# Rework of the `steps` phase: softplus by an additive correction, a four-deep ring for the B/C rows, and work re-split over ScalarE, VectorE and GpSimd

A Trainium2 kernel in raw Bass, reviewed for correctness before it was run.

## The reference

~~~python
import numpy as np
import jax
import jax.numpy as jnp
def _softmax(x, axis=-1):
    return jax.nn.softmax(x, axis=axis)
def _gelu(x):
    return jax.nn.gelu(x, approximate=True)
def _silu(x):
    return jax.nn.silu(x)
def _sigmoid(x):
    return jax.nn.sigmoid(x)
def _layernorm(x, axis=-1, eps=1e-05):
    m = jnp.mean(x, axis=axis, keepdims=True)
    v = jnp.var(x, axis=axis, keepdims=True)
    return (x - m) / jnp.sqrt(v + eps)
def _scatter_add(tgt, idx, src, axis=0):
    return tgt.at[idx].add(src)
def _segment_sum(src, seg, n):
    return jax.ops.segment_sum(src, seg, n)
kernel_name = 'mk_macaron_d1_jaxref_r8_0c67c9'
def setup_inputs(seed: int=0):
    np.random.seed(seed)
    _w = jnp.asarray
    def _L0_attn_setup():
        import jax, jax.numpy as jnp
        import numpy as np
        BATCH, L, DM, N, R = (2, 256, 128, 16, 64)
        DT_MIN, DT_MAX = (0.001, 0.1)
        key = jax.random.key(seed)
        ks = jax.random.split(key, 6)
        x = jax.random.normal(ks[0], (BATCH, L, DM), jnp.float32)
        W_in = jax.random.normal(ks[1], (DM, 2 * N), jnp.float32) / np.sqrt(DM)
        b_in = jnp.zeros((2 * N,), jnp.float32)
        W_dt1 = jax.random.normal(ks[2], (DM, R), jnp.float32) / np.sqrt(DM)
        b_dt1 = jnp.zeros((R,), jnp.float32)
        dt_std = R ** (-0.5)
        W_dt2 = jax.random.uniform(ks[3], (R, DM), jnp.float32, minval=-dt_std, maxval=dt_std)
        u = jax.random.uniform(ks[4], (DM,), jnp.float32)
        dt0 = jnp.exp(u * (np.log(DT_MAX) - np.log(DT_MIN)) + np.log(DT_MIN))
        b_dt2 = dt0 + jnp.log(-jnp.expm1(-dt0))
        A_row = -(1.0 + jnp.arange(N, dtype=jnp.float32))
        A = jnp.tile(A_row[None, None, None, :], (1, 1, DM, 1))
        D = jnp.ones((DM,), jnp.float32)
        return {'x': x, 'W_in': W_in, 'b_in': b_in, 'W_dt1': W_dt1, 'b_dt1': b_dt1, 'W_dt2': W_dt2, 'b_dt2': b_dt2, 'A': A, 'D': D}
    _L0_attn_in = _L0_attn_setup()
    def _L0_ffn_setup():
        import jax, jax.numpy as jnp
        import numpy as np
        B, T, D = (1, 128, 128)
        E, S, H = (8, 2, 512)
        key = jax.random.key(seed)
        kx, kg, k1, k2, k3 = jax.random.split(key, 5)
        X = jax.random.normal(kx, (B, T, D), jnp.float32)
        Wg = jax.random.normal(kg, (D, E), jnp.float32) * 0.02
        bg = jnp.zeros((E,), jnp.float32)
        W1 = jax.random.normal(k1, (E, D, H), jnp.float32) * 0.02
        W3 = jax.random.normal(k3, (E, D, H), jnp.float32) * 0.02
        W2 = jax.random.normal(k2, (E, H, D), jnp.float32) * 0.02
        return {'X': X, 'Wg': Wg, 'bg': bg, 'W1': W1, 'W2': W2, 'W3': W3}
    _L0_ffn_in = _L0_ffn_setup()
    _d = {'L0_attn_x': _L0_attn_in['x'], 'L0_attn_W_in': _L0_attn_in['W_in'], 'L0_attn_b_in': _L0_attn_in['b_in'], 'L0_attn_W_dt1': _L0_attn_in['W_dt1'], 'L0_attn_b_dt1': _L0_attn_in['b_dt1'], 'L0_attn_W_dt2': _L0_attn_in['W_dt2'], 'L0_attn_b_dt2': _L0_attn_in['b_dt2'], 'L0_attn_A': _L0_attn_in['A'], 'L0_attn_D': _L0_attn_in['D'], 'L0_ffn_Wg': _L0_ffn_in['Wg'], 'L0_ffn_bg': _L0_ffn_in['bg'], 'L0_ffn_W1': _L0_ffn_in['W1'], 'L0_ffn_W2': _L0_ffn_in['W2'], 'L0_ffn_W3': _L0_ffn_in['W3']}
    _x0 = _d['L0_attn_x']
    _d['L0_attn_x'] = jax.random.normal(jax.random.fold_in(jax.random.key(seed), 1), (4, 1024, 128), dtype=_x0.dtype)
    del _x0
    return _d
def reference(L0_attn_x, L0_attn_W_in, L0_attn_b_in, L0_attn_W_dt1, L0_attn_b_dt1, L0_attn_W_dt2, L0_attn_b_dt2, L0_attn_A, L0_attn_D, L0_ffn_Wg, L0_ffn_bg, L0_ffn_W1, L0_ffn_W2, L0_ffn_W3):
    def _L0_attn_ref(x, W_in, b_in, W_dt1, b_dt1, W_dt2, b_dt2, A, D):
        import jax, jax.numpy as jnp
        import numpy as np
        BATCH, L, DM, N, R = (2, 256, 128, 16, 64)
        DT_MIN, DT_MAX = (0.001, 0.1)
        BC = x @ W_in + b_in
        Bm, Cm = (BC[..., :N], BC[..., N:])
        dt = jax.nn.softplus((x @ W_dt1 + b_dt1) @ W_dt2 + b_dt2)
        dt = jnp.clip(dt, 1e-07, 1000000.0)
        tmp = A * dt[..., None]
        A_bar = jnp.exp(tmp)
        B_barX = jnp.expm1(tmp) / tmp * dt[..., None] * Bm[:, :, None, :] * x[..., None]
        def combine(e1, e2):
            a1, b1 = e1
            a2, b2 = e2
            return (a1 * a2, a2 * b1 + b2)
        _, h = jax.lax.associative_scan(combine, (A_bar, B_barX), axis=1)
        return jnp.sum(h * Cm[:, :, None, :], axis=-1) + D * x
    def _L0_ffn_ref(X, Wg, bg, W1, W2, W3):
        import jax, jax.numpy as jnp
        import numpy as np
        B, T, D = (1, 128, 128)
        E, S, H = (8, 2, 512)
        logits = jnp.einsum('btd,de->bte', X, Wg) + bg
        topv, topi = jax.lax.top_k(logits, S)
        w = jax.nn.softmax(topv, axis=-1)
        xs = X[:, :, None, :] * w[..., None]
        out = X
        for e in range(E):
            h = jax.nn.silu(jnp.einsum('btsd,dh->btsh', xs, W1[e])) * jnp.einsum('btsd,dh->btsh', xs, W3[e])
            y = jnp.einsum('btsh,hd->btsd', h, W2[e])
            mask = (topi == e)[..., None]
            out = out + jnp.where(mask, y, 0.0).sum(axis=2)
        return out
    x = L0_attn_x
    x = x + 0.5 * _L0_ffn_ref(_layernorm(x, axis=-1), L0_ffn_Wg, L0_ffn_bg, L0_ffn_W1, L0_ffn_W2, L0_ffn_W3)
    x = x + _L0_attn_ref(_layernorm(x, axis=-1), L0_attn_W_in, L0_attn_b_in, L0_attn_W_dt1, L0_attn_b_dt1, L0_attn_W_dt2, L0_attn_b_dt2, L0_attn_A, L0_attn_D)
    x = x + 0.5 * _L0_ffn_ref(_layernorm(x, axis=-1), L0_ffn_Wg, L0_ffn_bg, L0_ffn_W1, L0_ffn_W2, L0_ffn_W3)
    return x
_drawn_inputs = setup_inputs
def setup_inputs(seed=0):
    import zlib
    import numpy as np
    out = dict(_drawn_inputs(seed))
    spreads = {'L0_attn_b_in': (0.0, 0.8),
     'L0_attn_b_dt1': (0.0, 2.0),
     'L0_attn_D': (1.0, 0.2),
     'L0_ffn_bg': (0.0, 0.8)}
    factors = {'L0_ffn_Wg': 8.0, 'L0_ffn_W1': 8.0, 'L0_ffn_W2': 8.0, 'L0_ffn_W3': 8.0}
    for name, (base, spread) in spreads.items():
        noise = np.random.default_rng([zlib.crc32(name.encode()), seed]).standard_normal(out[name].shape)
        drawn = base * np.exp(spread * noise) if base else spread * noise
        out[name] = jnp.asarray(drawn.astype(out[name].dtype))
    for name, factor in factors.items():
        out[name] = (out[name] * factor).astype(out[name].dtype)
    return out
~~~

## The kernel before

This version passed the check below.

Parts that the change does not touch are left out, as marked.

~~~python
import concourse.bass as bass
from concourse import mybir
from contextlib import ExitStack
F32 = mybir.dt.float32
I32 = mybir.dt.int32
BF16 = mybir.dt.bfloat16
ALU = mybir.AluOpType
ACT = mybir.ActivationFunctionType
AX = mybir.AxisListType
P = 128
D = 128
SEQS, L = 4, 1024
T = SEQS * L
NT = T // P
TS = L // P
N = 16
R = 64
E, H = 8, 512
HC = H // P
S = 2
KT = S * T // P + E
BANK = 512
QN = T // BANK
EPS = 1e-5
BIG = 3.0e38
TINY = 1e-30
DT_MIN, DT_MAX = 1e-7, 1e6
def linker(dve, W):
    def link(ins):
        W["own_steps"] += 1
# ... lines 31 to 33 left out
def macaron(nc, x, W_in, b_in, W_dt1, b_dt1, W_dt2, b_dt2, A, Dp, Wg, bg, W1, W2, W3, out):
    xn_dram = nc.dram_tensor("xn_dram", (T, D), F32).ap()
    y_dram = nc.dram_tensor("y_dram", (S * T + KT * P, D), F32).ap()
    with ExitStack() as whole:
        def sb(name, shape, dt=F32):
            return whole.enter_context(nc.sbuf_tensor(name, shape, dt))
        X = sb("X", [P, NT, D])
        XN = sb("XN", [P, NT, D])
        XT = sb("XT", [D, T])
# ... lines 43 to 66 left out
        own_step = whole.enter_context(nc.semaphore("own_step"))
        own_steps = 0
        W = dict(locals())
        load_and_constants(nc, W)
        for layer in range(2):
            normalise(nc, W, f"n{layer}")
            with ExitStack() as ffn:
                def tb(name, shape, dt=F32):
                    return ffn.enter_context(nc.sbuf_tensor(f"{name}_{layer}", shape, dt))
# ... lines 76 to 82 left out
            if layer == 0:
                normalise(nc, W, "nm")
                with nc.sbuf_tensor("DT", [D, T], F32) as DT, nc.sbuf_tensor("BC3", [3 * 2 * N, T], BF16) as BC3:
# ... lines 86 to 88 left out
def load_and_constants(nc, W):
    with ExitStack() as c:
        loaded = c.enter_context(nc.semaphore("loaded"))
        made = c.enter_context(nc.semaphore("made"))
# ... lines 93 to 112 left out
        @block.gpsimd
        def _(pool):
            nc.gpsimd.memset(W["ident"][:, :], 0.0).then_inc(made, 1)
            nc.gpsimd.memset(W["before"][:, :], 1.0).then_inc(made, 1)
            nc.gpsimd.memset(W["ones"][:, :], 1.0)
            nc.gpsimd.memset(W["pick"][:, :, :], 0.0).then_inc(made, 1)
            for g in range(3):
                pool.wait_ge(made, 3 + g)
                rows = W["pick"][g * 2 * N:(g + 1) * 2 * N, :, :]
                nc.gpsimd.affine_select(out=rows, in_=rows, compare_op=ALU.not_equal, fill=1.0, base=0,
                                        pattern=[[-1, 2 * N], [0, P]], channel_multiplier=1).then_inc(made, 1)
            pool.wait_ge(made, 6)
            nc.gpsimd.affine_select(out=W["ident"][:, :], in_=W["ident"][:, :], compare_op=ALU.not_equal,
                                    fill=1.0, base=0, pattern=[[-1, P]], channel_multiplier=1)
# ... lines 127 to 146 left out
def normalise(nc, W, tag):
    X, XN, XT, ident = W["X"], W["XN"], W["XT"], W["ident"]
    with ExitStack() as c:
        sq = c.enter_context(nc.sbuf_tensor(f"sq_{tag}", [P, NT, D], F32))
        mean = c.enter_context(nc.sbuf_tensor(f"mean_{tag}", [P, NT], F32))
        var = c.enter_context(nc.sbuf_tensor(f"var_{tag}", [P, NT], F32))
        rstd = c.enter_context(nc.sbuf_tensor(f"rstd_{tag}", [P, NT], F32))
        psT = [c.enter_context(nc.psum_tensor(f"psT{j}_{tag}", [P, BANK], F32)) for j in range(4)]
        sem = lambda n: c.enter_context(nc.semaphore(f"{n}_{tag}"))
# ... lines 156 to 161 left out
        def _(dve):
            link = linker(dve, W)
            for b in range(SEQS):
# ... lines 165 to 167 left out
                nc.vector.tensor_tensor(seq(XN, b), seq(X, b),
                                        mean[:, cols].unsqueeze(2).to_broadcast([P, TS, D]),
                                        ALU.subtract).then_inc(centred, 1)
            for b in range(SEQS):
                cols = slice(TS * b, TS * (b + 1))
                dve.wait_ge(squared, b + 1)
                link(nc.vector.reduce_sum(var[:, cols], seq(sq, b), axis=AX.X))
                nc.vector.tensor_scalar(var[:, cols], var[:, cols], 1.0 / D, EPS, ALU.mult,
                                        ALU.add).then_inc(var_ready, 1)
            for b in range(SEQS):
                cols = slice(TS * b, TS * (b + 1))
                dve.wait_ge(sd_ready, b + 1)
                link(nc.vector.reciprocal(rstd[:, cols], rstd[:, cols]))
                nc.vector.tensor_tensor(seq(XN, b), seq(XN, b),
                                        rstd[:, cols].unsqueeze(2).to_broadcast([P, TS, D]),
                                        ALU.mult).then_inc(xn_ready, 1)
        @block.scalar
        def _(act):
# ... lines 186 to 197 left out
        def _(pe):
            per = BANK // P
            for q in range(QN):
# ... lines 201 to 203 left out
                for j in range(per):
                    last = nc.tensor.transpose(psT[q % 4][:, j * P:(j + 1) * P], XN[:, q * per + j, :],
                                               ident[:, :])
                last.then_inc(turned, 1)
        @block.sync
        def _(sp):
# ... lines 210 to 216 left out
def route(nc, W, layer):
    XT, ids, rev = W["XT"], W["ids"], W["rev"]
    CH = 8
    NCH = S * NT // CH
    with ExitStack() as c:
        tb = lambda n, shape, dt=F32: c.enter_context(nc.sbuf_tensor(f"{n}_{layer}", shape, dt))
# ... lines 223 to 245 left out
        psL = c.enter_context(nc.psum_tensor(f"psL_{layer}", [P, BANK], F32))
        psA = c.enter_context(nc.psum_tensor(f"psA_{layer}", [P, BANK], F32))
        psB = c.enter_context(nc.psum_tensor(f"psB_{layer}", [P, BANK], F32))
        psR = c.enter_context(nc.psum_tensor(f"psR_{layer}", [P, BANK], F32))
        sem = lambda n: c.enter_context(nc.semaphore(f"{n}_{layer}"))
# ... lines 251 to 254 left out
        def _(pe):
            for i in range(NT):
                last = nc.tensor.matmul(psL[:, i * E:(i + 1) * E], XT[:, i * P:(i + 1) * P], W["Wgs"][:, :],
                                        start=True, stop=True)
            last.then_inc(logits, 1)
            pe.wait_ge(chosen_ready, 1)
            flat = chosen[:, :, :].rearrange("p e i -> p (e i)")
            nc.tensor.matmul(psA[:, 0:E * NT], W["before"][:, :], flat, start=True, stop=True)
            nc.tensor.matmul(psB[:, 0:E * NT], W["ones"][:, :], flat, start=True, stop=True).then_inc(ranked, 1)
            for ch in range(NCH):
                pe.wait_ge(hot, ch + 1)
                for j in range(CH):
                    last = nc.tensor.matmul(psR[:, 0:2 * KT], ohR[:, ch % 2, j, :],
                                            ohK[:, ch % 2, j, :, :].rearrange("p a k -> p (a k)"),
                                            start=(ch == 0 and j == 0), stop=(ch == NCH - 1 and j == CH - 1))
                last.then_inc(used, 1)
        @block.scalar
        def _(act):
# ... lines 273 to 275 left out
        def _(dve):
# ... lines 277 to 293 left out
            v.tensor_tensor(chosen[:, :, :].rearrange("p e i -> p i e"), oh[0][:, :, :], oh[1][:, :, :],
                            ALU.add).then_inc(chosen_ready, 1)
            v.tensor_tensor(m[1][:, :], m[1][:, :], m[0][:, :], ALU.subtract).then_inc(gap, 1)
            dve.wait_ge(expd, 1)
            link(v.tensor_scalar(mq[:, :], m[1][:, :], 1.0, None, ALU.add))
# ... lines 299 to 303 left out
            link(v.tensor_tensor_scan(flat(inc), flat(W["notfirst"]), flat(tot), 0.0, ALU.mult, ALU.add))
            link(v.tensor_tensor(flat(pos), flat(inc), flat(tot), ALU.subtract))
            link(v.tensor_tensor(flat(pos), flat(pos), psA[:, 0:E * NT], ALU.add))
            link(v.tensor_scalar(cnt[:, :], inc[:, :, NT - 1], float(P - 1), None, ALU.add))
            link(v.tensor_single_scalar(cnt[:, :], cnt[:, :], 7, ALU.arith_shift_right))
            link(v.tensor_copy(tiles[:, :], cnt[:, :]))
            link(v.tensor_tensor_scan(tend[:, :], W["ones"][:, 0:E], tiles[:, :], 0.0, ALU.mult, ALU.add))
            link(v.tensor_tensor(toff[:, :], tend[:, :], tiles[:, :], ALU.subtract))
            link(v.tensor_scalar(toff[:, :], toff[:, :], float(P), None, ALU.mult))
            link(v.tensor_tensor(pos[:, :, :], pos[:, :, :],
                                 toff[:, :].unsqueeze(2).to_broadcast([P, E, NT]), ALU.add))
            for s in range(S):
                link(v.tensor_tensor(tmp[:, :, :], oh[s][:, :, :],
                                     pos[:, :, :].rearrange("p e i -> p i e"), ALU.mult))
                link(v.reduce_sum(ppos[:, s, :], tmp[:, :, :], axis=AX.X))
            link(v.tensor_copy(pint[:, :, :], ppos[:, :, :]))
            link(v.tensor_single_scalar(pint[:, :, :], pint[:, :, :], 7, ALU.arith_shift_right))
            link(v.tensor_copy(pk[:, :, :], pint[:, :, :]))
            link(v.scalar_tensor_tensor(pr[:, :, :], pk[:, :, :], -float(P), ppos[:, :, :], ALU.mult, ALU.add))
            for ch in range(NCH):
                s, i0 = ch // (NT // CH), ch % (NT // CH) * CH
# ... lines 325 to 331 left out
                link(v.tensor_tensor(o[:, :, 1, :], iK, col(pk).to_broadcast([P, CH, KT]), ALU.is_equal))
                link(v.tensor_tensor(o[:, :, 0, :], o[:, :, 1, :], col(ids).to_broadcast([P, CH, KT]), ALU.mult))
                v.tensor_tensor(o[:, :, 1, :], o[:, :, 1, :], col(w).to_broadcast([P, CH, KT]),
                                ALU.mult).then_inc(hot, 1)
            link(v.tensor_tensor(past[:, :, :], W["iotaK"][:, :].unsqueeze(2).to_broadcast([P, KT, E]),
                                 tend[:, :].unsqueeze(1).to_broadcast([P, KT, E]), ALU.is_ge))
            link(v.reduce_sum(nexp[:, :], past[:, :, :], axis=AX.X))
            v.tensor_scalar(W["expertW"][:, :], nexp[:, :], float(E - 1), None, ALU.min)
            dve.wait_ge(used, NCH)
            v.tensor_copy(W["wpos"][:, :], psR[:, KT:2 * KT])
            link(v.scalar_tensor_tensor(vrow[:, :], psR[:, 0:KT], 0.0, W["padrow"][:, :], ALU.is_equal, ALU.mult))
            link(v.scalar_tensor_tensor(W["rowY"][:, :], psR[:, 0:KT], -1.0, vrow[:, :], ALU.add, ALU.add))
            link(v.tensor_single_scalar(W["rowG"][:, :], W["rowY"][:, :], T - 1, ALU.bitwise_and))
def experts(nc, W, layer):
    J = 8
    LAG = 2
    AHEAD = 2
    rowG, rowY, wpos, expertW = W["rowG"], W["rowY"], W["wpos"], W["expertW"]
    with ExitStack() as c:
        tb = lambda n, shape, dt=F32: c.enter_context(nc.sbuf_tensor(f"{n}_{layer}", shape, dt))
        ps = lambda n: c.enter_context(nc.psum_tensor(f"{n}_{layer}", [P, BANK], F32))
        sem = lambda n: c.enter_context(nc.semaphore(f"{n}_{layer}"))
# ... lines 354 to 362 left out
        psX, psH = ps("psX"), ps("psH")
        passed = sem("passed")
        psG = [ps(f"psG{j}") for j in range(2)]
        psU = [ps(f"psU{j}") for j in range(2)]
        psY = [ps(f"psY{j}") for j in range(2)]
        gathered = [sem(f"gathered{j}") for j in range(J)]
        scattered = [sem(f"scattered{j}") for j in range(J)]
        gcol, ycol, weighted, x_turned, x_copied, up_g, up_u, silu_ready, hid_ready, h_turned, h_copied, \
            y_ready, y_copied = map(sem, ("gcol ycol weighted x_turned x_copied up_g up_u silu_ready hid_ready "
                                          "h_turned h_copied y_ready y_copied").split())
        block = c.enter_context(nc.Block())
        def column(t, k):
# ... lines 375 to 379 left out
        def wait(eng, sem_, k, back):
            if not isinstance(k, int) or k - back >= 0:
                eng.wait_ge(sem_, k - back + 1)
        @block.gpsimd
        def _(pool):
            def gather(k, j):
                wait(pool, weighted, k, J)
                nc.gpsimd.tensor_copy(colG[j][:, :], column(rowG, k)).then_inc(gcol, 1)
                pool.wait_ge(gcol, k + 1)
                pool.sem_inc(passed, 1)
                nc.gpsimd.indirect_dma_start(
                    xg[j][:, :], None, W["xn_dram"], bass.IndirectOffsetOnAxis(ap=colG[j][:, :], axis=0)
                ).then_inc(gathered[j], 16)
            def scatter(k, j):
                wait(pool, y_copied, k, 0)
                nc.gpsimd.tensor_copy(colY[j][:, :], column(rowY, k)).then_inc(ycol, 1)
                pool.wait_ge(ycol, k + 1)
                pool.sem_inc(passed, 1)
                nc.gpsimd.indirect_dma_start(
                    W["y_dram"], bass.IndirectOffsetOnAxis(ap=colY[j][:, :], axis=0), yb[j][:, :], None
                ).then_inc(scattered[j], 16)
            def step(k, j):
# ... lines 402 to 404 left out
            for k in range(J):
                step(k, k)
            turns(pool, step, 1, KT // J)
            for k in range(KT - J, KT):
                scatter(k, k % J)
            for j in range(J):
                pool.wait_ge(scattered[j], 16 * (KT // J))
        @block.vector
        def _(dve):
            def weigh(k, j, turn):
                dve.wait_ge(gathered[j], turn * 16 + 16)
                wait(dve, x_turned, k, 2)
                nc.vector.tensor_scalar(xw[j % 2][:, :], xg[j][:, :], column(wpos, k), None,
                                        ALU.mult).then_inc(weighted, 1)
            def multiply(k, j):
                wait(dve, silu_ready, k, 0)
                wait(dve, up_u, k, 0)
                wait(dve, h_turned, k, 2)
                nc.vector.tensor_tensor(hid[j % 2][:, :], sg[j % 2][:, :], psU[j % 2][:, :],
                                        ALU.mult).then_inc(hid_ready, 1)
            def take_y(k, j, turn):
                wait(dve, y_ready, k, 0)
# ... lines 427 to 449 left out
        def _(act):
# ... lines 451 to 475 left out
            for k in range(KT - J, KT + 1):
                step(k, k)
        @block.tensor
        def _(pe):
            def turn_x(k, j):
                wait(pe, weighted, k, 0)
                wait(pe, x_copied, k, 1)
                nc.tensor.transpose(psX[:, 0:P], xw[j % 2][:, :], W["ident"][:, :]).then_inc(x_turned, 1)
            def up(k, j):
                e = pe.value_load(expertW[0:1, bass.ds(k, 1)], min_val=0, max_val=E - 1)
                wait(pe, x_copied, k, 0)
                wait(pe, silu_ready, k, 2)
                nc.tensor.matmul(psG[j % 2][:, :], xT[j % 2][:, :], W["W1s"][:, bass.ds(e * H, H)],
                                 start=True, stop=True).then_inc(up_g, 1)
                wait(pe, hid_ready, k, 2)
                nc.tensor.matmul(psU[j % 2][:, :], xT[j % 2][:, :], W["W3s"][:, bass.ds(e * H, H)],
                                 start=True, stop=True).then_inc(up_u, 1)
            def turn_h(k, j):
                wait(pe, hid_ready, k, 0)
                wait(pe, h_copied, k, 1)
                for q in range(HC):
                    last = nc.tensor.transpose(psH[:, q * P:(q + 1) * P], hid[j % 2][:, q * P:(q + 1) * P],
                                               W["ident"][:, :])
                last.then_inc(h_turned, 1)
            def down(k, j):
                e = pe.value_load(expertW[0:1, bass.ds(k, 1)], min_val=0, max_val=E - 1)
                wait(pe, h_copied, k, 0)
                wait(pe, y_copied, k, 2)
                for q in range(HC):
                    last = nc.tensor.matmul(psY[j % 2][:, 0:D], hT[j % 2][:, q * P:(q + 1) * P],
                                            W["W2s"][:, bass.ds(e * (HC * D) + q * D, D)],
                                            start=(q == 0), stop=(q == HC - 1))
                last.then_inc(y_ready, 1)
            def step(k, j):
                inside = not isinstance(k, int)
# ... lines 511 to 513 left out
                    turn_x(k + AHEAD, j)
                if inside or 1 <= k <= KT:
                    turn_h(k - 1, j + 1)
                if inside or k >= LAG:
                    down(k - LAG, j)
            turn_x(0, 0)
            turn_x(1, 1)
            for k in range(J):
                step(k, k)
            turns(pe, step, 1, KT // J - 1)
            for k in range(KT - J, KT + LAG):
                step(k, k)
def combine(nc, W, layer):
    X, XN = W["X"], W["XN"]
    with ExitStack() as c:
        ya = c.enter_context(nc.sbuf_tensor(f"ya_{layer}", [P, S, NT, D], F32))
        sem = lambda n: c.enter_context(nc.semaphore(f"{n}_{layer}"))
        came = [sem(f"came{b}") for b in range(SEQS)]
        summed, sent = sem("summed"), sem("sent")
        block = c.enter_context(nc.Block())
        @block.sync
        def _(sp):
            rows = W["y_dram"][0:S * T, :].rearrange("(s i p) d -> p s i d", s=S, p=P)
            for b in range(SEQS):
                for s in range(S):
                    sp.dma_start(ya[:, s, TS * b:TS * (b + 1), :], rows[:, s, TS * b:TS * (b + 1), :]).then_inc(came[b], 16)
            if layer == 1:
                res = W["out"].rearrange("b (i p) d -> p (b i) d", p=P)
                for b in range(SEQS):
                    sp.wait_ge(summed, b + 1)
                    sp.dma_start(res[:, TS * b:TS * (b + 1), :], X[:, TS * b:TS * (b + 1), :]).then_inc(sent, 16)
                sp.wait_ge(sent, 16 * SEQS)
        @block.vector
        def _(dve):
            link = linker(dve, W)
            for b in range(SEQS):
                at = slice(TS * b, TS * (b + 1))
                dve.wait_ge(came[b], 16 * S)
                link(nc.vector.tensor_tensor(ya[:, 0, at, :], ya[:, 0, at, :], ya[:, 1, at, :], ALU.add))
                link(nc.vector.tensor_tensor(ya[:, 0, at, :], ya[:, 0, at, :], XN[:, at, :], ALU.add))
                nc.vector.scalar_tensor_tensor(X[:, at, :], ya[:, 0, at, :], 0.5, X[:, at, :], ALU.mult,
                                               ALU.add).then_inc(summed, 1)
def steps(nc, W):
    XT, DT, BC3 = W["XT"], W["DT"], W["BC3"]
    C = 2 * N
    with ExitStack() as c:
        tb = lambda n, shape: c.enter_context(nc.sbuf_tensor(n, shape, F32))
        ps = lambda n: c.enter_context(nc.psum_tensor(n, [P, BANK], F32))
        sem = lambda n: c.enter_context(nc.semaphore(n))
        W_in3 = tb("W_in3", [D, 3, C])
        b_in3 = tb("b_in3", [3 * C, 1])
        rT = [tb(f"rT{j}", [R, BANK]) for j in range(2)]
        bc = [tb(f"bc{j}", [3 * C, BANK]) for j in range(2)]
        u = W["XN"][:, :, :].rearrange("p i d -> p (i d)")
        lnu = tb("lnu", [D, T])
        den = tb("den", [D, T])
        psr = [ps(f"psr{j}") for j in range(2)]
        psz = [ps(f"psz{j}") for j in range(2)]
        psbc = [ps(f"psbc{j}") for j in range(2)]
        b3_loaded, w3_ready, low, low_c, bc_done, bc_taken, z_done, z_taken, abs_ready, u_ready, ln_ready, \
            lead_ready, rest_ready, mid_ready, last_ready, bc3_done, logged, times_u = map(
                sem, ("b3_loaded w3_ready low low_c bc_done bc_taken z_done z_taken abs_ready u_ready ln_ready "
                      "lead_ready rest_ready mid_ready last_ready bc3_done logged times_u").split())
        block = c.enter_context(nc.Block())
        cut = lambda t, q: t[:, q * BANK:(q + 1) * BANK]
        @block.sync
        def _(sp):
            for g in range(3):
                sp.dma_start(b_in3[g * C:(g + 1) * C, :],
                             W["b_in"].rearrange("(c a) -> c a", a=1)).then_inc(b3_loaded, 16)
        @block.tensor
        def _(pe):
            pe.wait_ge(w3_ready, 1)
            for q in range(QN + 1):
                if q < QN:
                    if q >= 2:
                        pe.wait_ge(low_c, q - 1)
                    nc.tensor.matmul(psr[q % 2][0:R, :], W["W_dt1s"][:, :], cut(XT, q), start=True,
                                     stop=True).then_inc(low, 1)
                    if q >= 2:
                        pe.wait_ge(bc_taken, q - 1)
                    nc.tensor.matmul(psbc[q % 2][0:3 * C, :], W_in3[:, :, :].rearrange("d g c -> d (g c)"),
                                     cut(XT, q), start=True, stop=True).then_inc(bc_done, 1)
                if q >= 1:
                    pe.wait_ge(low_c, q)
                    if q >= 3:
                        pe.wait_ge(z_taken, q - 2)
                    nc.tensor.matmul(psz[(q - 1) % 2][:, :], W["W_dt2s"][:, :], rT[(q - 1) % 2][:, :],
                                     start=True, stop=True).then_inc(z_done, 1)
        @block.scalar
        def _(act):
            act.wait_ge(b3_loaded, 48)
            for q in range(QN + 1):
                if q < QN:
                    act.wait_ge(low, q + 1)
                    if q >= 2:
                        act.wait_ge(z_done, q - 1)
                    nc.scalar.activation(rT[q % 2][:, :], psr[q % 2][0:R, :], ACT.Identity,
                                         bias=W["b_dt1c"][:, :]).then_inc(low_c, 1)
                    act.wait_ge(bc_done, q + 1)
                    if q >= 2:
                        act.wait_ge(bc3_done, q - 1)
                    nc.scalar.activation(bc[q % 2][:, :], psbc[q % 2][0:3 * C, :], ACT.Identity,
                                         bias=b_in3[:, :]).then_inc(bc_taken, 1)
                if q >= 1:
                    z = q - 1
                    act.wait_ge(z_done, z + 1)
                    nc.scalar.activation(cut(u, z), psz[z % 2][:, :], ACT.Abs,
                                         bias=W["b_dt2c"][:, :]).then_inc(abs_ready, 1)
                    nc.scalar.activation(cut(DT, z), psz[z % 2][:, :], ACT.Relu,
                                         bias=W["b_dt2c"][:, :]).then_inc(z_taken, 1)
                    act.wait_ge(abs_ready, z + 1)
                    nc.scalar.activation(cut(u, z), cut(u, z), ACT.Exp, scale=-1.0).then_inc(u_ready, 1)
            for q in range(QN):
                act.wait_ge(u_ready, q + 1)
                nc.scalar.activation(cut(lnu, q), cut(u, q), ACT.Ln, bias=1.0).then_inc(ln_ready, 1)
        @block.gpsimd
        def _(pool):
            for q in range(QN):
                b = bc[q % 2]
                pool.wait_ge(lead_ready, q + 1)
                nc.gpsimd.tensor_tensor(b[0:2 * C, :], b[0:2 * C, :], cut(BC3, q)[0:2 * C, :],
                                        ALU.subtract).then_inc(rest_ready, 1)
                pool.wait_ge(mid_ready, q + 1)
                nc.gpsimd.tensor_tensor(b[0:C, :], b[0:C, :], cut(BC3, q)[0:C, :],
                                        ALU.subtract).then_inc(last_ready, 1)
            for q in range(QN):
                pool.wait_ge(logged, q + 1)
                nc.gpsimd.tensor_tensor(cut(den, q), cut(den, q), cut(u, q), ALU.mult).then_inc(times_u, 1)
        @block.vector
        def _(dve):
            link = linker(dve, W)
            v = nc.vector
            v.tensor_copy(W_in3[:, :, :], W["W_ins"][:, :].unsqueeze(1).to_broadcast([D, 3, C])).then_inc(w3_ready, 1)
            def inverse(q):
                dve.wait_ge(u_ready, q + 1)
                link(v.tensor_scalar(cut(den, q), cut(u, q), 1.0, -1.0, ALU.add, ALU.add))
                link(v.tensor_scalar(cut(den, q), cut(den, q), TINY, None, ALU.max))
                link(v.reciprocal(cut(den, q), cut(den, q)))
            for q in range(QN + 1):
                if q < QN:
                    dve.wait_ge(bc_taken, q + 1)
                    v.tensor_copy(cut(BC3, q)[0:3 * C, :], bc[q % 2][:, :]).then_inc(lead_ready, 1)
                if q >= 1:
                    inverse(q - 1)
                if q < QN:
                    dve.wait_ge(rest_ready, q + 1)
                    v.tensor_copy(cut(BC3, q)[0:2 * C, :], bc[q % 2][0:2 * C, :]).then_inc(mid_ready, 1)
                    dve.wait_ge(last_ready, q + 1)
                    v.tensor_copy(cut(BC3, q)[0:C, :], bc[q % 2][0:C, :]).then_inc(bc3_done, 1)
            for q in range(QN + 1):
                if q < QN:
                    dve.wait_ge(ln_ready, q + 1)
                    v.scalar_tensor_tensor(cut(den, q), cut(lnu, q), TINY, cut(den, q), ALU.max,
                                           ALU.mult).then_inc(logged, 1)
                if q >= 1:
                    dve.wait_ge(times_u, q)
                    link(v.tensor_tensor(cut(DT, q - 1), cut(DT, q - 1), cut(den, q - 1), ALU.add))
                    link(v.tensor_scalar(cut(DT, q - 1), cut(DT, q - 1), DT_MIN, DT_MAX, ALU.max, ALU.min))
def scan(nc, W):
    XT, DT, X, BC3 = W["XT"], W["DT"], W["X"], W["BC3"]
    UN = T // BANK
    PT = BANK // P
    RING = 4
    PIECES = L // BANK
    BX_DVE = range(3, N, 4)
    BX_POOL = [n for n in range(N) if n not in BX_DVE]
    with ExitStack() as c:
        tb = lambda n, shape, dt=F32: c.enter_context(nc.sbuf_tensor(n, shape, dt))
        ps = lambda n: c.enter_context(nc.psum_tensor(n, [P, BANK], F32))
        sem = lambda n: c.enter_context(nc.semaphore(n))
        pick = W["pick"]
        th = [tb(f"th{j}", [D, BANK]) for j in range(RING)]
        bsb = [tb(f"bsb{j}", [D, BANK]) for j in range(2)]
        bxs = [tb(f"bxs{j}", [D, BANK]) for j in range(RING)]
        drv = [tb(f"drv{j}", [D, BANK]) for j in range(2)]
        h = [tb(f"h{j}", [D, BANK]) for j in range(2)]
        hc = [tb(f"hc{j}", [D, BANK]) for j in range(RING)]
        yT = tb("yT", [D, BANK])
        start = tb("start", [D, PIECES, N])
        abar = [ps(f"abar{j}") for j in range(RING)]
        psB, psY = ps("psBs"), ps("psYs")
        psC = [ps(f"psCs{j}") for j in range(2)]
        start_clear, b_there, b_kept, c_there, c_used, decayed, halved, h_kept, driven, bx_pool, bx_dve, expm1_there, \
            recurred, c_summed, y_taken, y_turned, y_added, passed = map(
                sem, ("start_clear b_there b_kept c_there c_used decayed halved h_kept driven bx_pool "
                      "bx_dve expm1_there recurred c_summed y_taken y_turned y_added passed").split())
        block = c.enter_context(nc.Block())
        def walk(*ops):
            def piece(u):
                for n in range(N):
                    for lead, op in ops:
                        du, dn = divmod(n + lead, N)
                        if not isinstance(u, int) or 0 <= u + du < UN:
                            op(u + du, dn)
            return piece
        def run(eng, *ops):
            piece = walk(*ops)
            for lead in range(5, 0, -1):
                for its, op in ops:
                    if its >= lead:
                        op(0, its - lead)
            piece(0)
            with eng.Fori(1, UN - 1) as u:
# ... lines 718 to 735 left out
        def cols(t, u):
            return t[:, bass.ds(u * BANK, BANK)]
        @block.tensor
        def _(pe):
            def spread_b(u, n):
                if (n - 1) % N in BX_DVE:
                    wait(pe, bx_dve, u, n, 1, BX_DVE)
                else:
                    wait(pe, b_kept, u, n, 1, BX_POOL)
                nc.tensor.matmul(psB[:, :], pick[:, n, :], cols(BC3, u), start=True, stop=True).then_inc(b_there, 1)
            def spread_c(u, n):
                wait(pe, c_used, u, n, 2)
                nc.tensor.matmul(psC[n % 2][:, :], pick[:, N + n, :], cols(BC3, u), start=True,
                                 stop=True).then_inc(c_there, 1)
            def sum_c(u, n):
                wait(pe, c_used, u, n)
                if n == 0 and later(u):
                    pe.wait_ge(y_added, u)
                nc.tensor.matmul(psY[:, :], W["ident"][:, :], hc[n % RING][:, :], start=(n == 0),
                                 stop=(n == N - 1)).then_inc(c_summed, 1)
            def turn_y(u, n):
                if n == N - 1:
                    pe.wait_ge(y_taken, u + 1)
                    for i in range(PT):
                        last = nc.tensor.transpose(psY[:, i * P:(i + 1) * P], yT[:, i * P:(i + 1) * P],
                                                   W["ident"][:, :])
                    last.then_inc(y_turned, 1)
            run(pe, (5, spread_b), (-3, turn_y), (-2, sum_c), (1, spread_c))
        @block.scalar
        def _(act):
            def keep_h(u, n):
                wait(act, recurred, u, n)
                nc.scalar.activation(start[:, 1, n:n + 1], h[n % 2][:, BANK - 1:BANK], ACT.Copy).then_inc(h_kept, 1)
            def decay(u, n):
                wait(act, recurred, u, n, RING)
                wait(act, driven, u, n, RING)
                act.sem_inc(passed, 1)
                nc.scalar.activation(abar[n % RING][:, :], cols(DT, u), ACT.Exp,
                                     scale=W["As"][:, n:n + 1]).then_inc(decayed, 1)
                nc.scalar.activation(th[n % RING][:, :], cols(DT, u), ACT.Tanh,
                                     scale=W["Ahalf"][:, n:n + 1]).then_inc(halved, 1)
            def keep_b(u, n):
# ... lines 778 to 782 left out
            run(act, (-1, keep_h), (3, decay), (4, keep_b))
        @block.gpsimd
        def _(pool):
            def drive(u, n):
                wait(pool, expm1_there, u, n)
                wait_bx(pool, u, n)
                wait(pool, recurred, u, n, 2)
                nc.gpsimd.tensor_tensor(drv[n % 2][:, :], th[n % RING][:, :], bxs[n % RING][:, :],
                                        ALU.mult).then_inc(driven, 1)
            def bx(u, n):
                if n not in BX_POOL:
                    return
                wait(pool, b_kept, u, n, 0, BX_POOL)
                wait(pool, driven, u, n, RING)
                pool.sem_inc(passed, 1)
                nc.gpsimd.tensor_tensor(bxs[n % RING][:, :], bsb[n % 2][:, :], cols(XT, u),
                                        ALU.mult).then_inc(bx_pool, 1)
            run(pool, (1, drive), (3, bx))
        @block.vector
        def _(dve):
            v = nc.vector
            def expm1(u, n):
                wait(dve, decayed, u, n)
                wait(dve, halved, u, n)
                v.scalar_tensor_tensor(th[n % RING][:, :], abar[n % RING][:, :], 1.0, th[n % RING][:, :], ALU.add,
                                       ALU.mult).then_inc(expm1_there, 1)
            def bx(u, n):
                if n not in BX_DVE:
                    return
                wait(dve, b_there, u, n)
                wait(dve, driven, u, n, RING)
                v.tensor_tensor(bxs[n % RING][:, :], psB[:, :], cols(XT, u), ALU.mult).then_inc(bx_dve, 1)
            def recur(u, n):
                wait(dve, driven, u, n)
                wait(dve, c_used, u, n, 2)
                wait(dve, h_kept, u, n, 2)
                v.tensor_tensor_scan(h[n % 2][:, :], abar[n % RING][:, :], drv[n % 2][:, :],
                                     starts(u, n), ALU.mult, ALU.add).then_inc(recurred, 1)
            def starts(u, n):
                if isinstance(u, int):
                    return start[:, u % PIECES, n:n + 1]
                return start[:, bass.ds(u % PIECES, 1), n:n + 1].rearrange("d a n -> d (a n)")
            def times_c(u, n):
# ... lines 826 to 828 left out
                v.scalar_tensor_tensor(hc[n % RING][:, :], h[n % 2][:, :], W["Ainv"][:, n:n + 1], psC[n % 2][:, :],
                                       ALU.mult, ALU.mult).then_inc(c_used, 1)
            def take_y(u, n):
                if n == N - 1:
                    wait(dve, c_summed, u, n)
                    if later(u):
                        dve.wait_ge(y_turned, u)
                    v.scalar_tensor_tensor(yT[:, :], cols(XT, u), W["Dc"][:, :], psY[:, :], ALU.mult,
                                           ALU.add).then_inc(y_taken, 1)
            def add_y(u, n):
                if n == N - 1:
                    dve.wait_ge(y_turned, u + 1)
                    at = X[:, bass.ds(u * PT, PT), :]
                    v.tensor_tensor(at, at, psY[:, :].rearrange("p (i d) -> p i d", d=D), ALU.add).then_inc(y_added, 1)
            v.memset(start[:, :, :], 0.0).then_inc(start_clear, 1)
            dve.wait_ge(start_clear, 1)
            run(dve, (4, bx), (2, expm1), (0, recur), (-1, times_c), (-2, take_y), (-3, add_y))
_INS = ['L0_attn_x', 'L0_attn_W_in', 'L0_attn_b_in', 'L0_attn_W_dt1', 'L0_attn_b_dt1', 'L0_attn_W_dt2',
        'L0_attn_b_dt2', 'L0_attn_A', 'L0_attn_D', 'L0_ffn_Wg', 'L0_ffn_bg', 'L0_ffn_W1', 'L0_ffn_W2', 'L0_ffn_W3']
def kernel(**inputs):
# ... lines 849 to 853 left out
    for name in _INS:
        a = np.ascontiguousarray(inputs[name])
        arrays[f"in_{name}"] = a
        args.append(nc.dram_tensor(f"in_{name}", a.shape, mybir.dt.from_np(a.dtype), kind="ExternalInput").ap())
    shape = inputs['L0_attn_x'].shape
    out = nc.dram_tensor("out_x", shape, F32, kind="ExternalOutput").ap()
# ... lines 860 to 863 left out
~~~

## The change

The `steps` phase computes dt = softplus(z) and splits the B/C projections into three bf16 parts. The rewrite replaces the ratio form of log1p, `ln(1+u)*u/((1+u)-1)`, by `ln(1+u) + (u - ((1+u)-1))`, which removes the reciprocal and two clamps. It moves the relu from ScalarE to VectorE, lets GpSimd write the third bf16 part straight into `BC3`, and deepens `bc` from two to four buffers. Every compute engine then runs a skewed software pipeline over the eight column blocks, so that, except for ScalarE in its last trip, no engine waits for its own latest result.

~~~diff
--- before.py
+++ after.py
@@ -555,26 +555,27 @@
                                                ALU.add).then_inc(summed, 1)
 def steps(nc, W):
     XT, DT, BC3 = W["XT"], W["DT"], W["BC3"]
     C = 2 * N
+    RB = 4
     with ExitStack() as c:
         tb = lambda n, shape: c.enter_context(nc.sbuf_tensor(n, shape, F32))
         ps = lambda n: c.enter_context(nc.psum_tensor(n, [P, BANK], F32))
         sem = lambda n: c.enter_context(nc.semaphore(n))
         W_in3 = tb("W_in3", [D, 3, C])
         b_in3 = tb("b_in3", [3 * C, 1])
         rT = [tb(f"rT{j}", [R, BANK]) for j in range(2)]
-        bc = [tb(f"bc{j}", [3 * C, BANK]) for j in range(2)]
+        bc = [tb(f"bc{j}", [3 * C, BANK]) for j in range(RB)]
         u = W["XN"][:, :, :].rearrange("p i d -> p (i d)")
         lnu = tb("lnu", [D, T])
-        den = tb("den", [D, T])
+        lost = tb("lost", [D, T])
         psr = [ps(f"psr{j}") for j in range(2)]
         psz = [ps(f"psz{j}") for j in range(2)]
         psbc = [ps(f"psbc{j}") for j in range(2)]
-        b3_loaded, w3_ready, low, low_c, bc_done, bc_taken, z_done, z_taken, abs_ready, u_ready, ln_ready, \
-            lead_ready, rest_ready, mid_ready, last_ready, bc3_done, logged, times_u = map(
-                sem, ("b3_loaded w3_ready low low_c bc_done bc_taken z_done z_taken abs_ready u_ready ln_ready "
-                      "lead_ready rest_ready mid_ready last_ready bc3_done logged times_u").split())
+        b3_loaded, w3_ready, low, low_c, bc_done, bc_taken, z_done, abs_ready, relu_ready, u_ready, ln_ready, \
+            lead_ready, rest_ready, mid_ready, last_ready, g_ready, lost_ready, base_ready, added = map(
+                sem, ("b3_loaded w3_ready low low_c bc_done bc_taken z_done abs_ready relu_ready u_ready ln_ready "
+                      "lead_ready rest_ready mid_ready last_ready g_ready lost_ready base_ready added").split())
         block = c.enter_context(nc.Block())
         cut = lambda t, q: t[:, q * BANK:(q + 1) * BANK]
         @block.sync
         def _(sp):
@@ -582,95 +583,102 @@
                 sp.dma_start(b_in3[g * C:(g + 1) * C, :],
                              W["b_in"].rearrange("(c a) -> c a", a=1)).then_inc(b3_loaded, 16)
         @block.tensor
         def _(pe):
-            pe.wait_ge(w3_ready, 1)
             for q in range(QN + 1):
                 if q < QN:
                     if q >= 2:
                         pe.wait_ge(low_c, q - 1)
                     nc.tensor.matmul(psr[q % 2][0:R, :], W["W_dt1s"][:, :], cut(XT, q), start=True,
                                      stop=True).then_inc(low, 1)
+                    if q == 0:
+                        pe.wait_ge(w3_ready, 1)
                     if q >= 2:
                         pe.wait_ge(bc_taken, q - 1)
                     nc.tensor.matmul(psbc[q % 2][0:3 * C, :], W_in3[:, :, :].rearrange("d g c -> d (g c)"),
                                      cut(XT, q), start=True, stop=True).then_inc(bc_done, 1)
                 if q >= 1:
-                    pe.wait_ge(low_c, q)
-                    if q >= 3:
-                        pe.wait_ge(z_taken, q - 2)
-                    nc.tensor.matmul(psz[(q - 1) % 2][:, :], W["W_dt2s"][:, :], rT[(q - 1) % 2][:, :],
+                    z = q - 1
+                    pe.wait_ge(low_c, z + 1)
+                    if z >= 2:
+                        pe.wait_ge(abs_ready, z - 1)
+                        pe.wait_ge(relu_ready, z - 1)
+                    nc.tensor.matmul(psz[z % 2][:, :], W["W_dt2s"][:, :], rT[z % 2][:, :],
                                      start=True, stop=True).then_inc(z_done, 1)
         @block.scalar
         def _(act):
             act.wait_ge(b3_loaded, 48)
             for q in range(QN + 1):
+                z = q - 1
                 if q < QN:
                     act.wait_ge(low, q + 1)
                     if q >= 2:
                         act.wait_ge(z_done, q - 1)
                     nc.scalar.activation(rT[q % 2][:, :], psr[q % 2][0:R, :], ACT.Identity,
                                          bias=W["b_dt1c"][:, :]).then_inc(low_c, 1)
-                    act.wait_ge(bc_done, q + 1)
-                    if q >= 2:
-                        act.wait_ge(bc3_done, q - 1)
-                    nc.scalar.activation(bc[q % 2][:, :], psbc[q % 2][0:3 * C, :], ACT.Identity,
-                                         bias=b_in3[:, :]).then_inc(bc_taken, 1)
                 if q >= 1:
-                    z = q - 1
                     act.wait_ge(z_done, z + 1)
                     nc.scalar.activation(cut(u, z), psz[z % 2][:, :], ACT.Abs,
                                          bias=W["b_dt2c"][:, :]).then_inc(abs_ready, 1)
-                    nc.scalar.activation(cut(DT, z), psz[z % 2][:, :], ACT.Relu,
-                                         bias=W["b_dt2c"][:, :]).then_inc(z_taken, 1)
+                if q < QN:
+                    act.wait_ge(bc_done, q + 1)
+                    if q >= RB:
+                        act.wait_ge(last_ready, q - RB + 1)
+                    nc.scalar.activation(bc[q % RB][:, :], psbc[q % 2][0:3 * C, :], ACT.Identity,
+                                         bias=b_in3[:, :]).then_inc(bc_taken, 1)
+                if q >= 1:
                     act.wait_ge(abs_ready, z + 1)
                     nc.scalar.activation(cut(u, z), cut(u, z), ACT.Exp, scale=-1.0).then_inc(u_ready, 1)
             for q in range(QN):
                 act.wait_ge(u_ready, q + 1)
                 nc.scalar.activation(cut(lnu, q), cut(u, q), ACT.Ln, bias=1.0).then_inc(ln_ready, 1)
         @block.gpsimd
         def _(pool):
-            for q in range(QN):
-                b = bc[q % 2]
-                pool.wait_ge(lead_ready, q + 1)
-                nc.gpsimd.tensor_tensor(b[0:2 * C, :], b[0:2 * C, :], cut(BC3, q)[0:2 * C, :],
-                                        ALU.subtract).then_inc(rest_ready, 1)
-                pool.wait_ge(mid_ready, q + 1)
-                nc.gpsimd.tensor_tensor(b[0:C, :], b[0:C, :], cut(BC3, q)[0:C, :],
-                                        ALU.subtract).then_inc(last_ready, 1)
-            for q in range(QN):
-                pool.wait_ge(logged, q + 1)
-                nc.gpsimd.tensor_tensor(cut(den, q), cut(den, q), cut(u, q), ALU.mult).then_inc(times_u, 1)
+            for q in range(QN + 3):
+                if q < QN:
+                    pool.wait_ge(lead_ready, q + 1)
+                    b = bc[q % RB]
+                    nc.gpsimd.tensor_tensor(b[0:2 * C, :], b[0:2 * C, :], cut(BC3, q)[0:2 * C, :],
+                                            ALU.subtract).then_inc(rest_ready, 1)
+                if 1 <= q <= QN:
+                    pool.wait_ge(mid_ready, q)
+                    b, last = bc[(q - 1) % RB], cut(BC3, q - 1)[0:C, :]
+                    nc.gpsimd.tensor_tensor(last, b[0:C, :], last, ALU.subtract).then_inc(last_ready, 1)
+                if q >= 3:
+                    z = q - 3
+                    pool.wait_ge(g_ready, z + 1)
+                    nc.gpsimd.tensor_tensor(cut(lost, z), cut(u, z), cut(lost, z), ALU.subtract).then_inc(lost_ready, 1)
         @block.vector
         def _(dve):
-            link = linker(dve, W)
             v = nc.vector
             v.tensor_copy(W_in3[:, :, :], W["W_ins"][:, :].unsqueeze(1).to_broadcast([D, 3, C])).then_inc(w3_ready, 1)
-            def inverse(q):
-                dve.wait_ge(u_ready, q + 1)
-                link(v.tensor_scalar(cut(den, q), cut(u, q), 1.0, -1.0, ALU.add, ALU.add))
-                link(v.tensor_scalar(cut(den, q), cut(den, q), TINY, None, ALU.max))
-                link(v.reciprocal(cut(den, q), cut(den, q)))
+            for q in range(QN + 4):
+                if q < QN:
+                    dve.wait_ge(bc_taken, q + 1)
+                    v.tensor_copy(cut(BC3, q)[0:3 * C, :], bc[q % RB][:, :]).then_inc(lead_ready, 1)
+                if 1 <= q <= QN:
+                    z = q - 1
+                    dve.wait_ge(z_done, z + 1)
+                    v.tensor_scalar(cut(DT, z), psz[z % 2][:, :], W["b_dt2c"][:, :], 0.0, ALU.add,
+                                    ALU.max).then_inc(relu_ready, 1)
+                    dve.wait_ge(rest_ready, q)
+                    v.tensor_copy(cut(BC3, z)[0:2 * C, :], bc[z % RB][0:2 * C, :]).then_inc(mid_ready, 1)
+                if 2 <= q <= QN + 1:
+                    z = q - 2
+                    dve.wait_ge(u_ready, z + 1)
+                    v.tensor_scalar(cut(lost, z), cut(u, z), 1.0, -1.0, ALU.add, ALU.add).then_inc(g_ready, 1)
+                if q >= 4:
+                    z = q - 4
+                    dve.wait_ge(lost_ready, z + 1)
+                    v.tensor_tensor(cut(DT, z), cut(DT, z), cut(lost, z), ALU.add).then_inc(base_ready, 1)
             for q in range(QN + 1):
                 if q < QN:
-                    dve.wait_ge(bc_taken, q + 1)
-                    v.tensor_copy(cut(BC3, q)[0:3 * C, :], bc[q % 2][:, :]).then_inc(lead_ready, 1)
+                    dve.wait_ge(base_ready, q + 1)
+                    dve.wait_ge(ln_ready, q + 1)
+                    v.tensor_tensor(cut(DT, q), cut(DT, q), cut(lnu, q), ALU.add).then_inc(added, 1)
                 if q >= 1:
-                    inverse(q - 1)
-                if q < QN:
-                    dve.wait_ge(rest_ready, q + 1)
-                    v.tensor_copy(cut(BC3, q)[0:2 * C, :], bc[q % 2][0:2 * C, :]).then_inc(mid_ready, 1)
-                    dve.wait_ge(last_ready, q + 1)
-                    v.tensor_copy(cut(BC3, q)[0:C, :], bc[q % 2][0:C, :]).then_inc(bc3_done, 1)
-            for q in range(QN + 1):
-                if q < QN:
-                    dve.wait_ge(ln_ready, q + 1)
-                    v.scalar_tensor_tensor(cut(den, q), cut(lnu, q), TINY, cut(den, q), ALU.max,
-                                           ALU.mult).then_inc(logged, 1)
-                if q >= 1:
-                    dve.wait_ge(times_u, q)
-                    link(v.tensor_tensor(cut(DT, q - 1), cut(DT, q - 1), cut(den, q - 1), ALU.add))
-                    link(v.tensor_scalar(cut(DT, q - 1), cut(DT, q - 1), DT_MIN, DT_MAX, ALU.max, ALU.min))
+                    dve.wait_ge(added, q)
+                    v.tensor_scalar(cut(DT, q - 1), cut(DT, q - 1), DT_MIN, DT_MAX, ALU.max, ALU.min)
 def scan(nc, W):
     XT, DT, X, BC3 = W["XT"], W["DT"], W["X"], W["BC3"]
     UN = T // BANK
     PT = BANK // P
~~~

## The check

The check is the build for the chip, then a run in the instruction-level simulator with its race detector on. The run must end, and the outputs must be finite and agree with the reference within bounds. The ways it can end:

A. it passes
B. a data race: two accesses to the same memory (SBUF, PSUM or DRAM) that nothing orders, a PSUM bank conflict among them
C. a semaphore race: a wait that different increments can meet, or an increment or clear that is not ordered with a wait and can change what the wait sees
D. deadlock or hang: instructions wait on each other for ever, whether the build finds the cycle, the simulator stops, or the run times out
E. NaN or inf turns up in an output or on the way
F. wrong values: finite, but they differ from the reference by more than the check allows
G. a read of memory that was never written or still holds another tile's data, or an access out of bounds
H. the build refuses the kernel: no space, an operand or instruction that the hardware rules do not allow, or a check of the builder such as low-precision accumulation
I. the chip stops the program with an error

## The review, before the run

QN is 8, and all blocks run q or z from 0 to 7.

**Tensor engine.** `psr` is reused after `low_c >= q-1` and `psbc` after `bc_taken >= q-1`; both mean that block q-2 was read. `psz[z % 2]` now has two readers, and the matmul waits for `abs_ready >= z-1` and `relu_ready >= z-1`, so both are done with z-2. `rT` is rewritten only after `z_done >= q-1`. The `w3_ready` wait still precedes the first use of `W_in3`. All safe.

**`bc` ring.** ScalarE overwrites slot q%4 after `last_ready >= q-3`, which covers block q-4. GpSimd raised it after waiting for `mid_ready`; VectorE raised that after `rest_ready`, which followed `lead_ready`. One wait covers every earlier user.

**`BC3`.** The lead copy writes 96 rows, the mid copy 64 rows after `rest_ready`, and GpSimd 32 rows in place after `mid_ready`. The final parts match the old ones. The output aliases `in1` with an identical pattern, so the elementwise update is sound.

**`u` and `lost`.** Abs, Exp and Ln are separated by `abs_ready` and `u_ready`. VectorE writes `lost` after `u_ready`, and GpSimd updates it after `g_ready`. After Exp, `u` is only read.

**`DT`.** Relu z is followed by the `lost` add in VectorE trip z+4. For z up to 5 the chain `relu_ready`, the z+2 matmul, `z_done` orders them. For z = 6 and 7 the order is relu, then the later `g_ready` increment, GpSimd, `lost_ready`. This needs a later increment to cover an earlier instruction on the same engine. The old code relied on the same for ScalarE: its Relu into `DT` for z = 6 and 7 was covered only by later `u_ready` and `ln_ready` increments, and it passed. The last two updates wait for `base_ready`, `ln_ready` and `added`.

**Counts.** GpSimd runs 11 trips: `rest` 0..7, `last` 0..7, `lost` 0..7. VectorE runs 12: lead 0..7, relu and mid 0..7, g 0..7, base 0..7. Every wait target on a compute semaphore is at most 8. Each compute semaphore has one incrementing engine, and `b3_loaded` reaches 48.

**Deadlock.** VectorE trip q needs GpSimd trip q-1, which needs VectorE trip q-1. ScalarE trip q needs GpSimd trip q-3. PE trip q needs VectorE trip q-2. All edges point backwards or to earlier lines of the same trip.

**Space and operands.** Six PSUM banks are used. SBUF grows by 4 KiB for `bc`; the visible large tensors total roughly 180 KiB per partition. The relu's pointer scalar plus immediate is an ordinary `tensor_scalar`. All compute operands start at partition 0.

**Numerics.** With w = fl(1+u), log1p(u) is ln(w) + (u-(w-1))/w to first order. Dropping the 1/w costs at most about half of a 6e-8 residue, and only when u is near 1. For u below 6e-8 the sum is u. No reciprocal is left, so no inf; everything read is written first.

**Least trusted place.** `psz[z % 2]` is read by ScalarE Abs and VectorE relu, both released by `z_done`. For z = 0..6 the relu follows the lead copy, which waits for `bc_taken`; ScalarE raises that after Abs, so the reads are ordered. At q = 8 there is no lead copy, so Abs 7 and relu 7 on `psz[1]` have no order. The Trainium skill's PSUM page says that two engines reading one bank and quadrant at once collide on silicon. Both accesses are reads, so there is no byte-level race. By rough timing Abs 7 ends about 1.2 µs after the last `bc_taken`, while VectorE still has five operations before relu 7. Only a detector that flags unordered reads of one bank would object. A `dve.wait_ge(abs_ready, z + 1)` would close it.

Chances: A 0.66, B 0.23, C 0.02, D 0.02, E 0.01, F 0.02, G 0.01, H 0.02, I 0.01.

Forecast: A

## The result

The version failed with a data race.

~~~text
PsumBankConflict: PSUM bank conflict (core 0): DVE READ(psz1) and the earlier Activation READ(psz1) both use PSUM bank 3, partitions 0-31, and nothing orders them: the earlier instruction is Activation instruction #280 and engine DVE is only synchronized with Activation instructions through #278. Two engines may not access one 2048-byte PSUM bank within the same 32-partition quadrant at the same time, reads included and whether or not their bytes overlap (here partitions 0-127 on Activation and 0-127 on DVE): the bank is one single-ported RAM per partition and the hardware does not arbitrate. On trn2 the NEFF runs to completion and NRT reports TRAINIUM_NC_ERROR_TYPE_PSUM_COLLISION (NRT_EXEC_COMPLETED_WITH_ERR, code 1004), a colliding read can return corrupted data and a colliding Activation or DVE write is mostly dropped; measured for every pairing of a PE write, an Activation read or write and a DVE read or write in one block, clean across quadrants and across banks. Order the two with a semaphore wait, or put them on different banks. (neuron-cc's scheduler fences such pairs, in a pass concourse does not run; Tile serializes the accesses to each PSUM bank.)
Prior Instruction I-3614 : ACT Activation wait:S[z_done]>=8 out=[dt.float32@XN_set+3584:[[4096, 128], [1, 512]]] in=[dt.float32@psz1_set:[[512, 128], [1, 512]], dt.float32@b_dt2c_set:[[1, 128], [1, 1]], 1, 0] func=ActivationFunctionType.Abs  update:S[abs_ready]++1
Current Instruction I-3751 : DVE TensorScalarPtr wait:S[z_done]>=8 out=[dt.float32@DT_set+3584:[[4096, 128], [1, 512]]] in=[dt.float32@psz1_set:[[512, 128], [1, 512]], dt.float32@b_dt2c_set:[[1, 128], [1, 1]], 0] op0=AluOpType.add reverse0=False op1=AluOpType.max reverse1=False apply_transpose=False is_tensor_scalar_addr=False is_scalar_tensor_tensor=False is_tensor_tensor_scan=False negate_second_output=False  update:S[relu_ready]++1
~~~

## The repair

A later version passed the same check. Against the failing version:

~~~diff
--- before.py
+++ after.py
@@ -594,19 +594,18 @@
                         pe.wait_ge(w3_ready, 1)
                     if q >= 2:
                         pe.wait_ge(bc_taken, q - 1)
                     nc.tensor.matmul(psbc[q % 2][0:3 * C, :], W_in3[:, :, :].rearrange("d g c -> d (g c)"),
                                      cut(XT, q), start=True, stop=True).then_inc(bc_done, 1)
                 if q >= 1:
                     z = q - 1
                     pe.wait_ge(low_c, z + 1)
                     if z >= 2:
-                        pe.wait_ge(abs_ready, z - 1)
                         pe.wait_ge(relu_ready, z - 1)
                     nc.tensor.matmul(psz[z % 2][:, :], W["W_dt2s"][:, :], rT[z % 2][:, :],
                                      start=True, stop=True).then_inc(z_done, 1)
         @block.scalar
         def _(act):
             act.wait_ge(b3_loaded, 48)
             for q in range(QN + 1):
                 z = q - 1
                 if q < QN:
@@ -651,19 +650,19 @@
         def _(dve):
             v = nc.vector
             v.tensor_copy(W_in3[:, :, :], W["W_ins"][:, :].unsqueeze(1).to_broadcast([D, 3, C])).then_inc(w3_ready, 1)
             for q in range(QN + 4):
                 if q < QN:
                     dve.wait_ge(bc_taken, q + 1)
                     v.tensor_copy(cut(BC3, q)[0:3 * C, :], bc[q % RB][:, :]).then_inc(lead_ready, 1)
                 if 1 <= q <= QN:
                     z = q - 1
-                    dve.wait_ge(z_done, z + 1)
+                    dve.wait_ge(abs_ready, z + 1)
                     v.tensor_scalar(cut(DT, z), psz[z % 2][:, :], W["b_dt2c"][:, :], 0.0, ALU.add,
                                     ALU.max).then_inc(relu_ready, 1)
                     dve.wait_ge(rest_ready, q)
                     v.tensor_copy(cut(BC3, z)[0:2 * C, :], bc[z % RB][0:2 * C, :]).then_inc(mid_ready, 1)
                 if 2 <= q <= QN + 1:
                     z = q - 2
                     dve.wait_ge(u_ready, z + 1)
                     v.tensor_scalar(cut(lost, z), cut(u, z), 1.0, -1.0, ALU.add, ALU.add).then_inc(g_ready, 1)
                 if q >= 4:
~~~

## Which parts matter

Each of these was run through the same check:

- only the part of the repair at lines 603 to 603 (from `pe.wait_ge(abs_ready, z - 1)`) of the failing version: failed with a data race, as before
- only the part of the repair at lines 660 to 660 (from `dve.wait_ge(z_done, z + 1)`) of the failing version: passed the check

## Why

**The lines.** In the VectorE block the relu reads `psz[z % 2]` after only `dve.wait_ge(z_done, z + 1)`. In the ScalarE block the Abs activation reads the same tile after `act.wait_ge(z_done, z + 1)`. The matmul that raises `z_done` therefore releases two readers on two engines, and neither of these waits orders one reader against the other. Before the change both readers of `psz`, Abs and Relu, were ScalarE instructions, so program order separated them.

**Why seven of the eight blocks are ordered anyway.** In trip q ScalarE issues the `rT` activation, then Abs of z = q-1, then the `bc` activation that raises `bc_taken` to q+1. In its own trip q VectorE first waits `dve.wait_ge(bc_taken, q + 1)` for the lead copy and then does the relu of z = q-1. Because `bc_taken` comes after Abs in ScalarE's order, that wait also covers Abs of the same block. This holds for q = 1 to 7, which is z = 0 to 6. The order is an accident of the lead copy standing in front of the relu.

**Why the last block is not ordered.** At q = 8, `if q < QN:` is false, so the lead copy and its wait are gone. VectorE's latest news of ScalarE comes from trip 7:

- `bc_taken >= 8`, raised by the `bc` activation of q = 7.
- `u_ready >= 6`, from z = 5, which is older.
- `z_done >= 8` adds nothing newer. The matmul behind it waited for `low_c >= 8` and `abs_ready >= 6`, both raised before that `bc` activation.

After the `bc` activation of q = 7, ScalarE issues Exp of z = 6 and then Abs of z = 7. Abs 7 is thus two activations past the last one VectorE knows of. That fits the message: the earlier access is "Activation instruction #280" and DVE is synchronised "only … through #278".

The printed instructions confirm the block. Both wait for `S[z_done]>=8`, both read `psz1`, and their outputs start at +3584 = 7 × 512. Bank 3 also fits `psz1` as the fourth tile allocated, after `psr0`, `psr1` and `psz0`.

**The repair.** Changing the wait to `dve.wait_ge(abs_ready, z + 1)` makes the relu of block z start only after Abs of block z has completed. Abs itself waited for `z_done`, so the old condition is still implied. It is an explicit order for every block, so it cures the conflict and does not merely silence the check. That one line, run alone, passed the check.

Removing `pe.wait_ge(abs_ready, z - 1)` from the matmul side has no part in the cure; run alone it failed with a data race, as before. It is a simplification. Since the relu of block z-2 follows Abs of that block, `relu_ready >= z-1` already implies that Abs of that block is done, so the matmul needs only that wait.

**What is not settled.** The failing run stopped at this conflict, so it does not show the numerical result. The runs do show that nothing else in the version stood in the way, since the one-line repair passed. Whether the two reads overlap in time on a chip was not run.

## On a chip

The fault is real on silicon if the two reads meet. The Trainium skill's PSUM page reports that a ScalarE read and a VectorE read of one bank and quadrant at the same time raise `PSUM_COLLISION` and mostly return wrong data. Nothing shown tells whether Abs 7 and relu 7 actually overlap in time; by code order VectorE has four more operations after the lead copy of q = 7 before relu 7, but nothing forces the gap.

## The review in hindsight

The review found the place, the trip and the cause, and even the repair: "At q = 8 there is no lead copy, so Abs 7 and relu 7 on `psz[1]` have no order", and "A `dve.wait_ge(abs_ready, z + 1)` would close it." It then forecast A and left B at 0.23.

The step that went wrong is "Both accesses are reads, so there is no byte-level race. … Only a detector that flags unordered reads of one bank would object." Both sentences are true as written; the error was to treat such a detector as unlikely, although outcome B in the check's own list names "a PSUM bank conflict among them". The Trainium skill's PSUM page, which the review had just cited, makes a PSUM hazard a matter of bank and quadrant, reads against reads included.

The timing estimate, Abs 7 ending "about 1.2 µs after the last `bc_taken`", was a second wrong turn. A detector that follows semaphore order takes no account of which instruction is likely to finish first. By the review's own tracing, no semaphore ordered the two reads, and that decided the case before any run.

The remaining tracing agrees with the results: the version with only the VectorE wait changed passed, so the `DT` chain, the `bc` ring and the numerics held.

## What to carry to other kernels

When a PSUM tile's second reader moves to another engine, order the two readers with a semaphore, even though both only read. A shared producer semaphore releases both and orders neither, and the hazard goes by bank and quadrant, not by bytes or by data flow.

In a skewed pipeline, trace the first and last trips separately. An order borrowed from a neighbouring stage's wait vanishes in the trip where that stage is switched off, as `if q < QN:` did at q = 8. Do not close such a gap with a timing estimate.
